# A change to a kernel

A Trainium2 kernel in Tile. Each change is traced through the code before it is run; then its result is given, and at the end why.

## The inputs

The reference program's inputs, by name, type and shape:

~~~text
x: float32 [16, 128, 1024]
ctx_4096: float32 [16, 128, 1024]
mask_SxS2_bk0: bool [128, 128]
L0_xattn_w_q: float32 [1024, 1024]
L0_xattn_w_k: float32 [256, 1024]
L0_xattn_w_v: float32 [256, 1024]
L0_xattn_w_out: float32 [1024, 1024]
L0_ffn_w12: float32 [2048, 1024]
L0_ffn_b12: float32 [2048]
L0_ffn_w3: float32 [1024, 1024]
L0_ffn_b3: float32 [1024]
~~~

## The kernel

This version passes the check below.

~~~python
from collections import deque
from contextlib import ExitStack
import concourse.bass as bass
import concourse.tile as tile
from concourse import mybir
from concourse.bass import ds, ts
from concourse.masks import make_identity
from concourse._compat import with_exitstack
F32 = mybir.dt.float32
U8 = mybir.dt.uint8
AF = mybir.ActivationFunctionType
ALU = mybir.AluOpType
AX = mybir.AxisListType
PSUM = bass.MemoryType.PSUM
P = 128
D = 1024
KC = D // P
HC = KC // 2
B = 16
S = 128
G = 8
GH = 2
GL = 4
HPG = 4
DH = 32
KV = G * DH
BLK = 4
NBLK = B // BLK
TOK = BLK * S
QSCALE = 1.0 / DH**0.5
FMIN = -3.4028234663852886e38
EPS = 1e-5
M = 1024
NSLOT = 22
NTMP = 13
class Stream:
    def __init__(self):
        self.work, self.debt = deque(), 0.0
    def add(self, *gens):
        self.work.extend(gens)
    def run(self, cost):
        self.debt += cost
        while self.work and self.debt > 0:
            try:
                self.debt -= next(self.work[0])
            except StopIteration:
                self.work.popleft()
        if not self.work:
            self.debt = 0.0
    def finish(self):
        while self.work:
            self.run(1e9)
@with_exitstack
def xattn_ffn_kernel(
    ctx: ExitStack,
    tc: tile.TileContext,
    x: bass.AP,
    xT: bass.AP,
    ctxT: bass.AP,
    mask: bass.AP,
    wkv: bass.AP,
    wq: bass.AP,
    wo: bass.AP,
    w12: bass.AP,
    b12: bass.AP,
    w3: bass.AP,
    b3: bass.AP,
    out: bass.AP,
):
    nc = tc.nc
    ctx.enter_context(tc.manual_schedule(engines={mybir.EngineType.PE}))
    const = ctx.enter_context(tc.tile_pool(name="const", bufs=1))
    slots = ctx.enter_context(tc.tile_pool(name="slots", bufs=NSLOT))
    temps = ctx.enter_context(tc.tile_pool(name="temps", bufs=NTMP))
    small = ctx.enter_context(tc.tile_pool(name="small", bufs=8))
    ps_s = ctx.enter_context(tc.tile_pool(name="ps_s", bufs=4, space=PSUM))
    ps_g = ctx.enter_context(tc.tile_pool(name="ps_g", bufs=4, space=PSUM))
    def slot(shape, name):
        return slots.tile([P, *shape], F32, tag="slot", name=name)
    def temp(shape, name):
        return temps.tile([P, *shape], F32, tag="tmp", name=name)
    def bank(name, pool=ps_g):
        return pool.tile([P, 512], F32, tag="ps", name=name)
    ident = const.tile([P, P], F32, tag="ident", name="ident")
    make_identity(nc, ident)
    fmin = const.tile([P, 1], F32, tag="fmin", name="fmin")
    nc.gpsimd.memset(fmin, FMIN)
    eps = const.tile([P, 1], F32, tag="eps", name="eps")
    nc.gpsimd.memset(eps, EPS)
    drop = const.tile([P, S], U8, tag="drop", name="drop")
    b12_sb = const.tile([P, 2 * KC], F32, tag="b12", name="b12_sb")
    def load(src, shape, name):
        t = slot(shape, name)
        nc.sync.dma_start(t, src)
        return t
    def chain(ps, pairs, cost=0.87, start=True, stop=True):
        for i, (lhsT, rhs) in enumerate(pairs):
            nc.tensor.matmul(
                ps, lhsT, rhs, start=start and i == 0, stop=stop and i == len(pairs) - 1,
                skip_group_check=True,
            )
            yield cost
    def mean_var(xt, dst, name):
        st = small.tile([P, 2, nc.vector.BN_STATS_DIM], F32, tag="st", name=f"st_{name}")
        for h in range(2):
            nc.vector.bn_stats(st[:, h, :], xt[:, ts(h, 512)])
        mv = small.tile([P, 2], F32, tag="mv", name=f"mv_{name}")
        nc.vector.bn_aggr(mv, st)
        nc.vector.tensor_copy(dst, mv)
    def inv_std(mr):
        nc.scalar.activation(mr[:, 1, :], mr[:, 1, :], AF.Sqrt, bias=eps)
        nc.vector.reciprocal(mr[:, 1, :], mr[:, 1, :])
    def weight_sums(Bs, name, eng):
        (B11, B12), (B21, B22) = Bs
        T1, T2, T4 = (slot([HC, 512], f"{name}_T{i}") for i in (1, 2, 4))
        eng.tensor_sub(T1, B12, B11)
        eng.tensor_sub(T2, B22, T1)
        eng.tensor_sub(B12, B22, B12)
        eng.tensor_sub(T4, B21, T2)
        return {1: B11, 2: B21, 3: B22, 4: T4, 5: T1, 6: T2, 7: B12}
    def left_sums(As, name, eng):
        (A11, A12), (A21, A22) = As
        Sm = slot([4, HC, P], f"{name}_S")
        S1, S2, S3, S4 = (Sm[:, i] for i in range(4))
        eng.tensor_add(S1, A21, A22)
        eng.tensor_sub(S2, S1, A11)
        eng.tensor_sub(S3, A11, A21)
        eng.tensor_sub(S4, A12, S2)
        return {1: A11, 2: A12, 3: S4, 4: A22, 5: S1, 6: S2, 7: S3}
    def product(A, R, i):
        return [(A[i][:, c, :], R[i][:, c, :]) for c in range(HC)]
    def seven(A, R, name, pool, done):
        b1 = bank(f"{name}_b1", pool)
        yield from chain(b1, product(A, R, 1), stop=False)
        p1 = temp([512], f"{name}_p1")
        nc.scalar.copy(p1, b1)
        b6 = bank(f"{name}_b6", pool)
        yield from chain(b6, product(A, R, 6))
        u1 = temp([512], f"{name}_u1")
        nc.vector.tensor_add(u1, b6, p1)
        b5 = bank(f"{name}_b5", pool)
        yield from chain(b5, product(A, R, 5), stop=False)
        u3 = temp([512], f"{name}_u3")
        nc.vector.tensor_add(u3, b5, u1)
        yield from chain(b1, product(A, R, 2), start=False)
        done((0, 0), None, b1)
        b7 = bank(f"{name}_b7", pool)
        yield from chain(b7, product(A, R, 7), stop=False)
        done((1, 1), u3, b7)
        yield from chain(b5, product(A, R, 3), start=False)
        done((0, 1), u1, b5)
        yield from chain(b7, product(A, R, 4), start=False)
        done((1, 0), u1, b7)
    blocks = [{} for _ in range(NBLK)]
    def load_ctx(b):
        blocks[b]["ctx"] = [load(ctxT[b, h], [HC, TOK], f"ctx_{b}_{h}") for h in range(2)]
    def load_x(b):
        blk = blocks[b]
        blk["xs"] = [load(x[ds(4 * b + 2 * i, 2)].rearrange("t p d -> p t d"), [2, D], f"xs_{b}_{i}") for i in range(2)]
        blk["xT"] = [load(xT[b, h], [HC, TOK], f"xT_{b}_{h}") for h in range(2)]
        blk["mr"] = small.tile([P, 2, BLK], F32, tag="mra", name=f"mr_a{b}")
    def stats(b, t):
        blk = blocks[b]
        mean_var(blk["xs"][t // 2][:, t % 2, :], blk["mr"][:, :, t], f"a{b}_{t}")
    def spread(b):
        blk = blocks[b]
        mr = blk["mr"]
        inv_std(mr)
        there = tc.dram_tile([2, BLK, P], F32, name=f"mr_dram_{b}")
        nc.sync.dma_start(there.rearrange("k t p -> p k t"), mr)
        blk["mrb"] = []
        for k in range(2):
            t = temp([TOK], f"mrb_{b}_{k}")
            nc.sync.dma_start(t, there[k].rearrange("t p -> (t p)").partition_broadcast(P))
            blk["mrb"].append(t)
    def spread_by_PE(b):
        blk = blocks[b]
        mr = blk["mr"]
        inv_std(mr)
        n = 2 * BLK
        pt = bank(f"mrt_{b}")
        nc.tensor.transpose(pt[:n, :P], mr.rearrange("p k t -> p (k t)"), ident)
        rows = temp([P], f"rows_{b}")[:n]
        nc.vector.tensor_copy(rows, pt[:n, :P])
        pick = slot([n, P], "pick")[:n]
        nc.vector.tensor_copy(pick, ident[:n, :n].unsqueeze(2).to_broadcast([n, n, P]))
        blk["mrb"] = []
        for k in range(2):
            ps = bank(f"mrp_{b}_{k}")
            for t in range(BLK):
                nc.tensor.matmul(ps[:, ts(t, P)], pick[:, k * BLK + t, :], rows, start=True, stop=True)
            tt = temp([TOK], f"mrb_{b}_{k}")
            nc.scalar.copy(tt, ps)
            blk["mrb"].append(tt)
    def norm(b, k):
        blk = blocks[b]
        t = blk["xT"][k // HC][:, k % HC, :]
        nc.vector.tensor_sub(t, t, blk["mrb"][0])
        nc.vector.tensor_mul(t, t, blk["mrb"][1])
    def key_value(b):
        blk = blocks[b]
        kv = slot([2, 2, TOK], f"kv_{b}")
        blk["KT"], blk["V"] = kv[:, 0], kv[:, 1].rearrange("p a (t v) -> p (a t) v", t=2)
    def key_pair(b, c, k):
        return wkv_sb[k // HC][:, k % HC, ts(c, P)], blocks[b]["ctx"][k // HC][:, k % HC, :]
    def value_pair(b, t, k):
        return blocks[b]["ctx"][k // HC][:, k % HC, ts(t, S)], wkv_sb[k // HC][:, k % HC, KV:]
    def put_keys(b, c, ps):
        nc.scalar.activation(blocks[b]["KT"][:, c, :], ps, AF.Copy, scale=QSCALE)
    def put_values(b, t, ps):
        nc.vector.tensor_copy(blocks[b]["V"][:, t, :], ps[:, :KV])
    def keys(b):
        key_value(b)
        for c in range(GH):
            ps = bank(f"pk_{b}_{c}")
            yield from chain(ps, [key_pair(b, c, k) for k in range(KC)])
            put_keys(b, c, ps)
            norm(b, c)
        for t in range(BLK):
            ps = bank(f"pv_{b}_{t}")
            yield from chain(ps[:, :KV], [value_pair(b, t, k) for k in range(KC)], cost=0.48)
            put_values(b, t, ps)
            norm(b, 2 + t)
        norm(b, 6)
        norm(b, 7)
    def first_keys():
        key_value(0)
        pk = [bank(f"pk_0_{c}") for c in range(GH)]
        pv = [bank(f"pv_0_{t}", ps_s) for t in range(BLK)]
        for k in range(KC):
            ends = {"start": k == 0, "stop": k == KC - 1}
            for c in range(GH):
                nc.tensor.matmul(pk[c], *key_pair(0, c, k), **ends)
            for t in range(BLK):
                nc.tensor.matmul(pv[t][:, :KV], *value_pair(0, t, k), **ends)
        for c in range(GH):
            put_keys(0, c, pk[c])
        for t in range(BLK):
            put_values(0, t, pv[t])
    def query_pair(b, c, k):
        return wq_sb[c // HC][k // HC][:, k % HC, ts(c % HC, P)], blocks[b]["xT"][k // HC][:, k % HC, :]
    def put_queries(b, c, ps):
        nc.scalar.copy(blocks[b]["QT"][c // HPG][:, c % HPG, :], ps)
    def queries(b):
        blk = blocks[b]
        blk["QT"] = []
        for c in range(KC):
            if c % HPG == 0:
                blk["QT"].append(slot([HPG, TOK], f"QT_{b}_{c // HPG}"))
            if b + 1 < NBLK:
                if c == 1:
                    load_x(b + 1)
                if 2 <= c < 6:
                    stats(b + 1, c - 2)
                if c == 6:
                    spread(b + 1)
            if b == 0 and c < HPG:
                if c == 0:
                    pq = [bank(f"pq_0_{i}", ps_s) for i in range(HPG)]
                    for k in range(KC):
                        norm(0, k)
                        for i in range(HPG):
                            nc.tensor.matmul(pq[i], *query_pair(0, i, k), start=k == 0, stop=k == KC - 1)
                            yield 0.87
                put_queries(b, c, pq[c])
                continue
            ps = bank(f"pq_{b}_{c}")
            yield from chain(ps, [query_pair(b, c, k) for k in range(KC)])
            put_queries(b, c, ps)
    OT, spilled = {}, {}
    def scores(b, bt, gh):
        blk = blocks[b]
        toks = ts(bt % BLK, S)
        ps = [bank(f"s_{bt}_{gh}_{gl}", ps_s).rearrange("p (h k) -> p h k", h=HPG) for gl in range(GL)]
        for j in range(HPG):
            for gl in range(GL):
                rows = ds(gl * DH, DH)
                nc.tensor.matmul(
                    ps[gl][:, j, :], blk["QT"][gh][rows, j, toks], blk["KT"][rows, gh, toks],
                    start=True, stop=True,
                )
        numbers = []
        for gl in range(GL):
            nc.vector.copy_predicated(
                ps[gl],
                drop.unsqueeze(1).to_broadcast([P, HPG, S]),
                fmin.unsqueeze(1).to_broadcast([P, HPG, S]),
            )
            nmax = small.tile([P, HPG], F32, tag="nmax", name=f"nmax_{bt}_{gh}_{gl}")
            nc.vector.tensor_reduce(nmax, ps[gl], AX.X, ALU.max, negate=True)
            p = temp([HPG, S], f"p_{bt}_{gh}_{gl}")
            total = small.tile([P, HPG], F32, tag="sum", name=f"sum_{bt}_{gh}_{gl}")
            for j in range(HPG):
                nc.scalar.activation(
                    p[:, j, :], ps[gl][:, j, :], AF.Exp, bias=nmax[:, j : j + 1],
                    accum_out=total[:, j : j + 1],
                )
            inv = small.tile([P, HPG], F32, tag="inv", name=f"inv_{bt}_{gh}_{gl}")
            nc.vector.reciprocal(inv, total)
            nc.gpsimd.tensor_mul(p, p, inv.unsqueeze(2).to_broadcast([P, HPG, S]))
            numbers.append(p)
        return numbers
    def flip(bt, gh, gl, p):
        pt = bank(f"pt_{bt}_{gh}_{gl}").rearrange("p (h k) -> p h k", h=HPG)
        for j in range(HPG):
            nc.tensor.transpose(pt[:, j, :], p[:, j, :], ident)
        pT = temp([HPG, S], f"pT_{bt}_{gh}_{gl}")
        nc.vector.tensor_copy(pT, pt)
        return pT
    def values(b, bt, gh, pTs):
        if bt % 2 == 0 and gh == 0:
            OT[bt // 2] = slot([2, KC, S], f"OT_{bt // 2}")
        o = bank(f"o_{bt}_{gh}").rearrange("p (h k) -> p h k", h=HPG)
        for gl in range(GL):
            nc.tensor.matmul(
                o[ds(gl * DH, DH), :, :], blocks[b]["V"][:, bt % BLK, ts(gh * GL + gl, DH)], pTs[gl],
                start=True, stop=True,
            )
        nc.scalar.copy(OT[bt // 2][:, bt % 2, ts(gh, HPG), :], o)
        if bt % 2 == 1 and gh == GH - 1 and b < 2:
            r = bt // 2
            spilled[r] = tc.dram_tile([P, 2, KC, S], F32, name=f"OT_dram_{r}")
            nc.sync.dma_start(spilled[r], OT.pop(r))
    x1_dram, xn_dram, xnT = {}, {}, {}
    def load_wo():
        wo_sb.extend([load(wo[h, j], [HC, 512], f"wo_{h}_{j}") for j in range(2)] for h in range(2))
        yield 0.0
    def load_pair(r):
        if r in spilled:
            OT[r] = load(spilled[r], [2, KC, S], f"OTr_{r}")
        xp = load(x[ds(2 * r, 2)].rearrange("t p d -> p t d"), [2, D], f"xp_{r}")
        pair_in[r] = xp
    pair_in, left_in = {}, {}
    def left_O(r):
        A = OT.pop(r)
        left_in[r] = left_sums([[A[:, t, ts(h, HC), :] for h in range(2)] for t in range(2)], f"O{r}", nc.gpsimd)
    def into(xp):
        def done(rc, s, ps):
            part = xp[:, rc[0], ts(rc[1], 512)]
            if s is not None:
                nc.gpsimd.tensor_add(part, part, s)
            nc.vector.tensor_add(part, part, ps)
        return done
    def O_round(r, pool, last):
        R = wo_R[0]
        xp = pair_in.pop(r)
        if r + 1 < B // 2:
            load_pair(r + 1)
        yield from seven(left_in.pop(r), R, f"O{r}", pool, into(xp))
        if r + 1 < B // 2:
            left_O(r + 1)
        after[r] = xp
    after = {}
    def settle(r):
        xp = after.pop(r)
        mr = small.tile([P, 2, 2], F32, tag="mrf", name=f"mr_f{r}")
        for t in range(2):
            mean_var(xp[:, t, :], mr[:, :, t], f"f{r}_{t}")
        inv_std(mr)
        xn = slot([2, D], f"xn_{r}")
        for t in range(2):
            nc.vector.tensor_scalar(
                xn[:, t, :], xp[:, t, :], mr[:, 0, t : t + 1], mr[:, 1, t : t + 1], ALU.subtract, ALU.mult,
            )
        x1_dram[r] = tc.dram_tile([P, 2, D], F32, name=f"x1_dram_{r}")
        nc.sync.dma_start(x1_dram[r], xp)
        if r < B // 4:
            xn_in[r] = xn
        else:
            xn_dram[r] = tc.dram_tile([P, 2, D], F32, name=f"xn_dram_{r}")
            nc.sync.dma_start(xn_dram[r], xn)
    xn_in = {}
    def turn(r, pool):
        b, half = divmod(r // 2, 2)
        if r not in xn_in:
            xn_in[r] = load(xn_dram[r], [2, D], f"xnr_{r}")
        if r % 4 == 0:
            xnT[b] = [[None, None], [None, None]]
        if r % 2 == 0:
            for h in range(2):
                xnT[b][h][half] = slot([HC, 512], f"xnT_{b}_{h}_{half}")
        xn = xn_in.pop(r)
        for t in range(2):
            for h in range(2):
                pt = bank(f"xt_{r}_{t}_{h}", pool).rearrange("p (c k) -> p c k", c=HC)
                for c in range(HC):
                    nc.tensor.transpose(pt[:, c, :], xn[:, t, ts(h * HC + c, P)], ident)
                    yield 0.17
                dst = xnT[b][h][half][:, :, ts(2 * (r % 2) + t, P)]
                if h == 0:
                    nc.vector.tensor_copy(dst, pt)
                else:
                    nc.scalar.copy(dst, pt)
    nc.sync.dma_start(drop, mask)
    wkv_sb = [slot([HC, 512], f"wkv_{h}") for h in range(2)]
    blocks[0]["ctx"] = [slot([HC, TOK], f"ctx_0_{h}") for h in range(2)]
    for h in range(2):
        for k in range(HC):
            nc.sync.dma_start(wkv_sb[h][:, k, :], wkv[h][:, k, :])
            nc.sync.dma_start(blocks[0]["ctx"][h][:, k, :], ctxT[0, h][:, k, :])
    load_x(0)
    wq_sb = [[load(wq[i, h], [HC, 512], f"wq_{i}_{h}") for h in range(2)] for i in range(2)]
    nc.sync.dma_start(b12_sb, b12)
    nc.vector.tensor_scalar(drop, drop, 0.0, None, ALU.is_equal)
    wo_sb, wo_R = [], []
    pools = (ps_g, ps_s)
    def sums_wo():
        wo_R.append(weight_sums(wo_sb, "wo", nc.vector))
        load_pair(0)
        left_O(0)
        yield 0.0
    stream = Stream()
    first_keys()
    for t in range(BLK):
        stats(0, t)
    spread_by_PE(0)
    load_ctx(1)
    stream.add(queries(0))
    stream.finish()
    pending = None
    EARLY = 3
    for b in range(NBLK):
        if b + 1 < NBLK:
            stream.add(keys(b + 1))
            if b + 2 == NBLK:
                stream.add(load_wo())
            stream.add(queries(b + 1))
            share = 86.0 / 8
        else:
            stream.add(sums_wo())
            stream.add(*(O_round(r, ps_g, False) for r in range(EARLY)))
            share = 24.4 * EARLY / 8
        for i in range(BLK * GH):
            bt, gh = b * BLK + i // GH, i % GH
            if b + 2 < NBLK and i == 4:
                load_ctx(b + 2)
            p = scores(b, bt, gh)
            stream.run(share * 0.4)
            pTs = []
            for gl in range(GL):
                if pending is not None:
                    pb, pbt, pgh, pp = pending
                    pTs.append(flip(pbt, pgh, gl, pp[gl]))
                stream.run(share * 0.15)
            if pending is not None:
                values(pb, pbt, pgh, pTs)
            pending = (b, bt, gh, p)
        if b + 1 < NBLK:
            stream.finish()
    pb, pbt, pgh, pp = pending
    stream.run(share * 0.5)
    pTs = [flip(pbt, pgh, gl, pp[gl]) for gl in range(GL)]
    stream.finish()
    values(pb, pbt, pgh, pTs)
    w12_in, w12_A = {}, {}
    def load_w12(T, m):
        w12_in[T, m] = load(w12[m], [4, HC, P], f"w12_{T}_{m}")
    def sums_w12(T, m):
        t = w12_in.pop((T, m))
        w12_A[T, m] = left_sums([[t[:, 2 * a + h] for h in range(2)] for a in range(2)], f"w12_{T}_{m}", nc.gpsimd)
    for r in range(EARLY):
        settle(r)
    for r in range(EARLY, B // 2):
        if r == 6:
            load_w12(0, 0)
            load_w12(0, 1)
        stream.add(O_round(r, pools[r % 2], True))
        if r < 7:
            stream.run(12.0)
            stream.work.appendleft(turn(r - EARLY, pools[(r + 1) % 2]))
        else:
            R = weight_sums(xnT.pop(0), "xnT0", nc.vector)
            sums_w12(0, 0)
        stream.finish()
        settle(r)
    hT = {}
    def gated(T, m):
        bg, bv = b12_sb[:, m : m + 1], b12_sb[:, KC + m : KC + m + 1]
        gate = {}
        def sigmoid(c, ps, src):
            sg = temp([512], f"sg_{T}_{m}_{c}")
            nc.scalar.activation(sg, src, AF.Sigmoid, bias=bg)
            nc.vector.scalar_tensor_tensor(sg, src, bg, sg, ALU.add, ALU.mult)
            gate[c] = sg
        def done(rc, s, ps):
            r, c = rc
            src = ps
            if s is not None:
                src = temp([512], f"c_{T}_{m}_{r}_{c}")
                nc.vector.tensor_add(src, ps, s)
            if r == 0:
                sigmoid(c, ps, src)
            else:
                held[c] = src
            if c in gate and c in held:
                nc.vector.scalar_tensor_tensor(
                    hT[T][m // HC][c][:, m % HC, :], held[c], bv, gate[c], ALU.add, ALU.mult,
                )
        held = {}
        return done
    def FFN1(T, R):
        hT[T] = [[None, None], [None, None]]
        for m in range(KC):
            if m % HC == 0:
                for c in range(2):
                    hT[T][m // HC][c] = slot([HC, 512], f"hT_{T}_{m // HC}_{c}")
            if m + 2 < KC:
                load_w12(T, m + 2)
            if m + 1 < KC:
                sums_w12(T, m + 1)
            yield from seven(w12_A.pop((T, m)), R, f"F{T}_{m}", pools[m % 2], gated(T, m))
    def left_h(T, u):
        h = hT[T]
        left_in[T, u] = left_sums([[h[k][c][:, :, ts(u, P)] for k in range(2)] for c in range(2)], f"h{T}_{u}", nc.gpsimd)
    b3_sb = slot([D], "b3_sb")
    nc.sync.dma_start(b3_sb, b3.partition_broadcast(P))
    def load_x1(T, u):
        xp = slot([2, D], f"x1_{T}_{u}")
        for c in range(2):
            t = 8 * T + 4 * c + u
            nc.sync.dma_start(xp[:, c, :], x1_dram[t // 2][:, t % 2, :])
        nc.gpsimd.tensor_add(xp, xp, b3_sb.unsqueeze(1).to_broadcast([P, 2, D]))
        pair_in[T, u] = xp
    def FFN2(T, u, pool):
        xp = pair_in.pop((T, u))
        if u + 1 < 4:
            load_x1(T, u + 1)
            left_h(T, u + 1)
        put = into(xp)
        def done(rc, s, ps):
            put(rc, s, ps)
            r, c = rc
            nc.sync.dma_start(out[8 * T + 4 * r + u][:, ts(c, 512)], xp[:, r, ts(c, 512)])
        yield from seven(left_in.pop((T, u)), w3_R, f"y{T}_{u}", pool, done)
    for T in range(2):
        stream.add(FFN1(T, R))
        if T == 0:
            stream.run(24.0)
            w3_sb = [[load(w3[h, j], [HC, 512], f"w3_{h}_{j}") for j in range(2)] for h in range(2)]
            stream.run(24.0)
            w3_R = weight_sums(w3_sb, "w3", nc.vector)
        stream.finish()
        load_x1(T, 0)
        left_h(T, 0)
        for u in range(4):
            stream.add(FFN2(T, u, pools[u % 2]))
            if T == 0:
                if u < 2:
                    stream.run(6.0)
                    for r in (4 + 2 * u, 5 + 2 * u):
                        stream.work.appendleft(turn(r, pools[(u + 1) % 2]))
                        stream.run(12.0)
                if u == 3:
                    R = weight_sums(xnT.pop(1), "xnT1", nc.vector)
                    load_w12(1, 0)
                    load_w12(1, 1)
                    sums_w12(1, 0)
            stream.finish()
def _blocks(wT):
    import numpy as np
    k, n = wT.shape
    return np.ascontiguousarray(wT.reshape(2, HC, P, n // 512, 512).transpose(0, 3, 2, 1, 4))
def kernel(**inputs):
    import numpy as np
    import concourse.bacc as bacc
    from concourse.bass_utils import run_bass_kernel_spmd
    a = {k: np.asarray(v) for k, v in inputs.items()}
    wq, wo = a["L0_xattn_w_q"], a["L0_xattn_w_out"]
    wq = wq.reshape(GH, GL, HPG, DH, D).transpose(0, 2, 1, 3, 4).reshape(D, D)
    wo = wo.reshape(D, GH, GL, HPG, DH).transpose(0, 1, 3, 2, 4).reshape(D, D)
    wkv = np.concatenate([a["L0_xattn_w_k"], a["L0_xattn_w_v"]], axis=0)
    w12 = a["L0_ffn_w12"].reshape(2, KC, P, 2, HC, P).transpose(1, 5, 0, 3, 4, 2)
    xT, ctxT = (
        a[n].reshape(NBLK, TOK, 2, HC, P).transpose(0, 2, 4, 3, 1) for n in ("x", "ctx_4096")
    )
    ins = {
        "x": a["x"],
        "xT": xT,
        "ctxT": ctxT,
        "mask": a["mask_SxS2_bk0"],
        "wkv": _blocks(wkv.T)[:, 0],
        "wq": _blocks(wq.T).transpose(1, 0, 2, 3, 4),
        "wo": _blocks(wo.T),
        "w12": w12.reshape(KC, P, 4, HC, P),
        "b12": a["L0_ffn_b12"].reshape(2 * KC, P).T,
        "w3": _blocks(a["L0_ffn_w3"].T),
        "b3": a["L0_ffn_b3"],
    }
    nc = bacc.Bacc("TRN2", target_bir_lowering=False, num_devices=1)
    arrays, args = {}, []
    for name, v in ins.items():
        v = np.ascontiguousarray(v)
        arrays[f"in_{name}_dram"] = v
        args.append(
            nc.dram_tensor(f"in_{name}_dram", v.shape, mybir.dt.from_np(v.dtype), kind="ExternalInput").ap()
        )
    args.append(nc.dram_tensor("out_0_dram", (B, S, D), F32, kind="ExternalOutput").ap())
    with tile.TileContext(nc) as tc:
        xattn_ffn_kernel(tc, *args)
    r = run_bass_kernel_spmd(nc, [arrays], core_ids=[0])
    return r.results[0]["out_0_dram"]
~~~

## The check

Each version is built for the chip and then run in the instruction-level simulator with its race detector on. The run must end, and the outputs must be finite and agree with the reference within bounds. A version can fail by a data race, a semaphore race, a deadlock, NaN or inf, wrong values, a read of memory that it has not written, or a refusal by the build. The simulator fills memory that was never written with NaN and refuses most reads of bytes that still belong to an earlier tile. Tile gives a tile its slot at its first write; tiles of one tag take their slots in the order in which the code first writes them, while other ready work may be reordered; a deadlock over slots is found when the kernel is built.

## Change 1, to the kernel above

~~~diff
--- before.py
+++ after.py
@@ -173,7 +173,12 @@
             t = temp([TOK], f"mrb_{b}_{k}")
             nc.sync.dma_start(t, there[k].rearrange("t p -> (t p)").partition_broadcast(P))
             blk["mrb"].append(t)
-    def spread_by_PE(b):
+    def make_pick():
+        n = 2 * BLK
+        pick = slot([n, P], "pick")[:n]
+        nc.vector.tensor_copy(pick, ident[:n, :n].unsqueeze(2).to_broadcast([n, n, P]))
+        return pick
+    def spread_by_PE(b, pick):
         blk = blocks[b]
         mr = blk["mr"]
         inv_std(mr)
@@ -182,8 +187,6 @@
         nc.tensor.transpose(pt[:n, :P], mr.rearrange("p k t -> p (k t)"), ident)
         rows = temp([P], f"rows_{b}")[:n]
         nc.vector.tensor_copy(rows, pt[:n, :P])
-        pick = slot([n, P], "pick")[:n]
-        nc.vector.tensor_copy(pick, ident[:n, :n].unsqueeze(2).to_broadcast([n, n, P]))
         blk["mrb"] = []
         for k in range(2):
             ps = bank(f"mrp_{b}_{k}")
@@ -317,7 +320,7 @@
                 start=True, stop=True,
             )
         nc.scalar.copy(OT[bt // 2][:, bt % 2, ts(gh, HPG), :], o)
-        if bt % 2 == 1 and gh == GH - 1 and b < 2:
+        if bt % 2 == 1 and gh == GH - 1 and b + 1 < NBLK:
             r = bt // 2
             spilled[r] = tc.dram_tile([P, 2, KC, S], F32, name=f"OT_dram_{r}")
             nc.sync.dma_start(spilled[r], OT.pop(r))
@@ -362,6 +365,7 @@
             nc.vector.tensor_scalar(
                 xn[:, t, :], xp[:, t, :], mr[:, 0, t : t + 1], mr[:, 1, t : t + 1], ALU.subtract, ALU.mult,
             )
+        nc.gpsimd.tensor_add(xp, xp, b3_sb.unsqueeze(1).to_broadcast([P, 2, D]))
         x1_dram[r] = tc.dram_tile([P, 2, D], F32, name=f"x1_dram_{r}")
         nc.sync.dma_start(x1_dram[r], xp)
         if r < B // 4:
@@ -391,16 +395,16 @@
                     nc.vector.tensor_copy(dst, pt)
                 else:
                     nc.scalar.copy(dst, pt)
-    nc.sync.dma_start(drop, mask)
     wkv_sb = [slot([HC, 512], f"wkv_{h}") for h in range(2)]
     blocks[0]["ctx"] = [slot([HC, TOK], f"ctx_0_{h}") for h in range(2)]
     for h in range(2):
         for k in range(HC):
             nc.sync.dma_start(wkv_sb[h][:, k, :], wkv[h][:, k, :])
-            nc.sync.dma_start(blocks[0]["ctx"][h][:, k, :], ctxT[0, h][:, k, :])
+            nc.scalar.dma_start(blocks[0]["ctx"][h][:, k, :], ctxT[0, h][:, k, :])
     load_x(0)
     wq_sb = [[load(wq[i, h], [HC, 512], f"wq_{i}_{h}") for h in range(2)] for i in range(2)]
     nc.sync.dma_start(b12_sb, b12)
+    nc.sync.dma_start(drop, mask)
     nc.vector.tensor_scalar(drop, drop, 0.0, None, ALU.is_equal)
     wo_sb, wo_R = [], []
     pools = (ps_g, ps_s)
@@ -410,15 +414,16 @@
         left_O(0)
         yield 0.0
     stream = Stream()
+    pick = make_pick()
     first_keys()
     for t in range(BLK):
         stats(0, t)
-    spread_by_PE(0)
+    spread_by_PE(0, pick)
     load_ctx(1)
     stream.add(queries(0))
     stream.finish()
     pending = None
-    EARLY = 3
+    EARLY = 4
     for b in range(NBLK):
         if b + 1 < NBLK:
             stream.add(keys(b + 1))
@@ -429,7 +434,7 @@
         else:
             stream.add(sums_wo())
             stream.add(*(O_round(r, ps_g, False) for r in range(EARLY)))
-            share = 24.4 * EARLY / 8
+            share = (24.4 * EARLY - 20.0) / 8
         for i in range(BLK * GH):
             bt, gh = b * BLK + i // GH, i % GH
             if b + 2 < NBLK and i == 4:
@@ -448,8 +453,11 @@
         if b + 1 < NBLK:
             stream.finish()
     pb, pbt, pgh, pp = pending
-    stream.run(share * 0.5)
-    pTs = [flip(pbt, pgh, gl, pp[gl]) for gl in range(GL)]
+    stream.run(9.0)
+    pTs = []
+    for gl in range(GL):
+        pTs.append(flip(pbt, pgh, gl, pp[gl]))
+        stream.run(2.5)
     stream.finish()
     values(pb, pbt, pgh, pTs)
     w12_in, w12_A = {}, {}
@@ -458,6 +466,8 @@
     def sums_w12(T, m):
         t = w12_in.pop((T, m))
         w12_A[T, m] = left_sums([[t[:, 2 * a + h] for h in range(2)] for a in range(2)], f"w12_{T}_{m}", nc.gpsimd)
+    b3_sb = slot([D], "b3_sb")
+    nc.sync.dma_start(b3_sb, b3.partition_broadcast(P))
     for r in range(EARLY):
         settle(r)
     for r in range(EARLY, B // 2):
@@ -512,14 +522,11 @@
     def left_h(T, u):
         h = hT[T]
         left_in[T, u] = left_sums([[h[k][c][:, :, ts(u, P)] for k in range(2)] for c in range(2)], f"h{T}_{u}", nc.gpsimd)
-    b3_sb = slot([D], "b3_sb")
-    nc.sync.dma_start(b3_sb, b3.partition_broadcast(P))
     def load_x1(T, u):
         xp = slot([2, D], f"x1_{T}_{u}")
         for c in range(2):
             t = 8 * T + 4 * c + u
             nc.sync.dma_start(xp[:, c, :], x1_dram[t // 2][:, t % 2, :])
-        nc.gpsimd.tensor_add(xp, xp, b3_sb.unsqueeze(1).to_broadcast([P, 2, D]))
         pair_in[T, u] = xp
     def FFN2(T, u, pool):
         xp = pair_in.pop((T, u))
~~~

### Trace

1. The hunks in the diff's order.
 - `make_pick` splits `pick` out of `spread_by_PE`, on tag "slot".
 - `spread_by_PE` takes `pick` as an argument.
 - The spill condition goes from `b < 2` to `b + 1 < NBLK`, touching `OT` slots and `OT_dram_4` and `OT_dram_5`.
 - `settle` adds `b3_sb` to `xp` on gpsimd before the store to `x1_dram`.
 - The `drop` load moves behind `b12`, and the first `ctx` loads go to the scalar queue.
 - `pick` is made before `first_keys`.
 - `EARLY` goes from 3 to 4, and `share` becomes 9.7.
 - The last flips are interleaved with `stream.run`, touching ps_g banks and temps.
 - `b3_sb` is loaded before the settles, and the add leaves `load_x1`.

2. `pick`: does anything read it before its write? `ident` is written by `make_identity` first, and `nc.vector.tensor_copy(pick, ident[:n, :n]...)` fills all 8 by 128 columns on 8 partitions. The matmuls read `pick[:, k * BLK + t, :]`, with indices 0 to 7. The start holds wkv 2, ctx 2, xs 2, xT 2, wq 4, pick 1 and kv 1, which is 14 of 22 slots. Closed.

3. `drop`: the mask DMA into `drop` still stands before `nc.vector.tensor_scalar(drop, drop, 0.0, ...)`, and the first reader is in `scores`. Tile places the waits. The scalar queue may issue a plain DMA; the Trainium skill's DMA page lists SP and ACT as the HWDGE issuers. Closed.

4. Spill: can pairs 4 and 5 be taken before they exist? `values(2, 11, 1, ...)` runs in trip i = 0 of b = 3 and sets `spilled[5]`; `spilled[4]` was set during b = 2. `load_pair(4)` now runs inside `O_round(3)`. `stream.run` in block 3 starts with `sums_wo` and three whole rounds, so `O_round(3)` comes far later than i = 0. Pair 6 is not in `spilled`, and `left_O(6)` pops `OT[6]`, written at bt 12 and 13. Closed by these lines.

5. `b3_sb` in `settle`: the closure name is bound and its DMA issued before `for r in range(EARLY): settle(r)`. `xn` is computed from `xp` earlier in program order than the in-place add, so normalization sees the sum without the bias, and the store sees it with the bias. `load_x1` no longer adds it, so the bias enters once. Both add operands are in SBUF, legal for GpSimd. Closed.

6. Slots with `EARLY` 4: can first writes in code order starve? Inside `O_round(3)`: wo and its sums 7, xp 0 to 3 make 4, `OTr_3` and `O3_S` 2, `OTr_4` and `xp_4` 2, OT 6 and 7 make 2, kv and QT of block 3 make 3. That is 20, and `O4_S` makes 21. At the early settles: 7 + 3 (pair 4) + 2 (OT 6, 7) + 1 (`b3_sb`) + 4 (xn) + at most 4 (xp) = 21. At r = 4: 7 + 1 + 3 + 2 + 2 + 4 = 19, two `xnT` slots make 21, and `O5_S` makes 22. At r = 6 the peak also reaches about 22, and earlier readers there need none of the later tiles. No cycle over slots appears.

7. Interleaved last flips: do banks or temps lock? `seven` keeps b1, b5 and b7 live, three of the four ps_g banks. A `pt` takes the fourth and is freed by the vector copy into `pT`. b6 is freed by the `u1` add, which needs no later PE work. The main loop interleaves the same two generators, and here only 4 p, growing pT and 3 temps of `seven` exist, at most about 8 of 13. `values` comes after `finish`, with four `pTs` in the list. Closed.

8. `EARLY` in the loop `for r in range(EARLY, B // 2)`: which turns run? The line is `stream.work.appendleft(turn(r - EARLY, pools[(r + 1) % 2]))` under `if r < 7`. With `EARLY` 3, r = 3, 4, 5, 6 gave turns 0, 1, 2, 3. With `EARLY` 4, r = 4 gives turn 0, r = 5 gives turn 1, r = 6 gives turn 2, and r = 7 takes the `else` branch. Is turn 3 issued elsewhere? The only other call is in the FFN2 loop, `for r in (4 + 2 * u, 5 + 2 * u)` with u 0 and 1, which gives 4, 5, 6, 7. Turn 3 is never issued, and `xn_in[3]` is never popped.

9. What did turn 3 write? For r = 3, `b, half = divmod(1, 2)` is (0, 1), and `dst = xnT[b][h][half][:, :, ts(2 * (r % 2) + t, P)]` covers columns 256 to 511 of `xnT_0_0_1` and `xnT_0_1_1`. Turn 2 allocates both tiles and writes columns 0 to 255 only, since `r % 2` is 0 and t is 0 or 1. No other line writes those tiles before the sums.

10. The first reader: at r = 7, `R = weight_sums(xnT.pop(0), "xnT0", nc.vector)`. There B12 is `xnT_0_0_1` and B22 is `xnT_0_1_1`, each read over the full `[HC, 512]`. `eng.tensor_sub(T1, B12, B11)` reads columns 256 to 511 of B12 in each of four chunks, 1 KiB of every 2 KiB. These bytes were not written under that tile. By step 6 nearly every slot has served earlier tiles, so the bytes still belong to an earlier tile; in a fresh slot they would be NaN. Queue order does not matter, because no instruction that writes them exists.

11. Ranking: steps 2 to 7 leave no earlier fault and no build cycle, although the slot total runs close to 22. Step 10 is certain on every schedule and comes before FFN1. Refusal of the read should precede any value comparison, so the forecast is a read of memory not written under its tile, first at the `T1` subtraction for `xnT0`.

Verdict before the run: it reads memory that it has not written, or goes out of bounds (chance of passing: 2 in 100).

### Result

The version read memory that it had not written, or went out of bounds.

~~~text
RuntimeError: Attempt to read data for sbuf tensor xnT_0_0_1_4786 (id: 837) accessed memory that's potentially conflicting with
  - O5_S_4630 (line 79, id: 813)
~~~

## Trying a fix

Steps 8 to 10 found this fault: `xnT_0_0_1_4786` (id 837) is the half-written B12, and `O5_S_4630` (id 813, line 79) is its slot's earlier tile. A repair must issue turn 3 before `weight_sums`; at r = 6, behind turn 2, one patch fills both tiles.

~~~diff
--- before.py
+++ after.py
@@ -478,4 +478,6 @@
         if r < 7:
             stream.run(12.0)
+            if r == 6:
+                stream.work.appendleft(turn(3, pools[(r + 1) % 2]))
             stream.work.appendleft(turn(r - EARLY, pools[(r + 1) % 2]))
         else:
~~~

Turn 2 stands leftmost and creates both tiles; turn 3 follows, pops `xn_in[3]` and fills columns 256 to 511 before r = 7. At r = 6 the slots peak at 21 of 22, and the `xnT0` sums with the first w12 sums reach 21. Both turns use ps_s while round 6 holds ps_g. The remaining risk is a fault hidden behind the refused read, such as in the moved bias; the code shows none. Chance of passing: 92 in 100.

The patched version passed the check.

The pass confirms that turn 3 was the missing writer and that the build finds no deadlock over slots; it does not confirm the forecast's count of 21, and the patched version was not run on a chip. The patch cures the fault and keeps `EARLY` at 4. It gives up even spacing, since two turns precede the rest of round 6, and its literals 6 and 3 fit only `EARLY` at 4. By the code, turn 3 could also run at r = 7, before `weight_sums`; that was not tried.

## Why change 1 failed

By the check's text, most reads of bytes that still belong to an earlier tile are refused, and a tile gets its slot at its first write. The message shows that this first write does not make the rest of the slot readable: bytes that `xnT_0_0_1` never wrote still counted as those of `O5_S`. `EARLY` at 3 protected these lines: r = 3 to 6 gave turns 0 to 3.

A chip would be harmed too: by the code, nothing writes those columns, so old bytes would enter T1 and FFN1 for token tiles 6 and 7 (not run).

The trace in hindsight. The forecast was right. Steps 8 to 10 decided it.

Step 6's "At r = 4: 7 + 1 + 3 + 2 + 2 + 4 = 19" adds up: wo and its sums are 7, `b3_sb` is 1, pair 4 is three slots (`OTr_4`, `xp_4`, `O4_S`), pair 5 brings `OTr_5` and `xp_5`, OT 6 and 7 are two, and xn counts four. It supposes that no xp lingers, and it counts `xn_3`, which by step 8 has no reader in the failing version. In the patched version turn 3 reads `xn_3` at r = 6, so its slot is held until then. Step 7's "the same two generators" is loose: `flip` is a plain function, and of the two only the rounds in the stream yield.

The result settles step 6's doubt about slots for the failing version: the build ended. It also confirms the alternative of an earlier tile's bytes in step 10.

To carry over. When a constant that sets a loop's first index changes, list every call whose argument derives from it and check that the union still covers each producer index that the later reads need.
